# A change to a kernel

A Trainium2 kernel in raw Bass. Each change is traced through the code before it is run; then its result is given, and at the end why.

## The inputs

From the reference program:

~~~python
kernel_name = 'mk_dlrm_tower_d1_rec_r8_1f0086'
~~~

The reference program's inputs, by name, type and shape:

~~~text
r_bottom_output: float32 [2048, 128]
ids: int32 [2048, 26]
tbl_0: float32 [1000, 128]
tbl_1: float32 [1250, 128]
tbl_2: float32 [1250, 128]
tbl_3: float32 [1250, 128]
tbl_4: float32 [1250, 128]
tbl_5: float32 [1250, 128]
tbl_6: float32 [12500, 128]
tbl_7: float32 [1250, 128]
tbl_8: float32 [12500, 128]
tbl_9: float32 [12500, 128]
tbl_10: float32 [125000, 128]
tbl_11: float32 [12500, 128]
tbl_12: float32 [1250, 128]
tbl_13: float32 [1250, 128]
tbl_14: float32 [1250, 128]
tbl_15: float32 [12500, 128]
tbl_16: float32 [1250, 128]
tbl_17: float32 [12500, 128]
tbl_18: float32 [12500, 128]
tbl_19: float32 [1250, 128]
tbl_20: float32 [1000, 128]
tbl_21: float32 [1000, 128]
tbl_22: float32 [12500, 128]
tbl_23: float32 [1250, 128]
tbl_24: float32 [1250, 128]
tbl_25: float32 [1000, 128]
W_top1: float32 [479, 512]
b_top1: float32 [512]
W_top2: float32 [512, 256]
b_top2: float32 [256]
W_top3: float32 [256, 1]
~~~

## The kernel

This version passes the check below. Lines that stand in the diff are not repeated here, as marked.

~~~python
import concourse.bass as bass
from concourse import mybir
from contextlib import ExitStack
BATCH = 2048
D = 128
N_TABLES = 26
N_FEAT = N_TABLES + 1
P = 128
TILES = BATCH // P
PAIR = 2
STEPS = TILES // PAIR
MB = PAIR * P
ROWS_PER_BLOCK = 125
ONE_HOT = {1: 1250, 2: 1250, 3: 1250, 4: 1250, 5: 1250, 0: 1000, 20: 1000, 21: 1000, 25: 1000}
OH = list(ONE_HOT)
# ... lines 16 to 29 stand in the diff
ROWS_PER_K = 9
KT = N_FEAT // ROWS_PER_K
KP = ROWS_PER_K * HALF
# ... lines 33 to 73 stand in the diff
    ALU = mybir.AluOpType
    ctx = ExitStack()
    with ctx:
        def sb(name, shape, dt=fp32):
            return ctx.enter_context(nc.sbuf_tensor(name, shape, dt))
        def ps(name, shape):
            return ctx.enter_context(nc.psum_tensor(name, shape, fp32))
        def sem(name):
            return ctx.enter_context(nc.semaphore(name))
        NG = len(GATHERED)
        ids_sb = sb("ids_sb", [P, TILES, NG], mybir.dt.uint32)
# ... lines 85 to 105 stand in the diff
        table_lo = sb("table_lo", [ROWS_PER_BLOCK, sum(OH_BLOCKS), D], fp32r)
        onehot = [sb(f"onehot{i}", [ROWS_PER_BLOCK, MAX_BLOCKS, MB], fp32r) for i in range(2)]
        ring = [ps(f"ring{i}", [P, GROUP, P]) for i in range(BANKS)]
        row_ids_ps = ps("row_ids_ps", [P, len(BLOCK_KINDS), 512 // len(BLOCK_KINDS)])
# ... lines 110 to 120 stand in the diff
        s_ident = sem("ident_ready")
        s_gz = sem("gram_psum_zeroed")
        s_emb = [[sem(f"gathered_{s}_{j}") for j in range(GROUPS)] for s in range(PAIR)]
        s_hi = sem("table_hi_ready")
        s_lo = sem("table_lo_ready")
        s_oh = sem("onehot_ready")
        s_fill = sem("ring_filled")
        s_free = sem("ring_copied_out")
        s_gram = sem("gram_done")
        s_gT = sem("gram_transposed")
        s_wrap = sem("gram_wrapped")
        s_pack = sem("pairs_packed")
        s_m1 = sem("h1_products")
        s_h1 = sem("h1_ready")
        s_m2 = sem("h2_products")
        s_h2 = sem("h2_biased")
        s_y = sem("y_ready")
# ... lines 138 to 194 stand in the diff
        @block.gpsimd
        def _(pool):
            pool.memset(ident[:, :], 0.0).then_inc(s_id0, 1)
# ... lines 198 to 234 stand in the diff
                    for part in (table_hi, table_lo):
                        last = pe.matmul(out, part[:, OH_AT[m] + b, :], onehot[m % 2][:, b, :],
                                         start=(b == 0 and part is table_hi), stop=(b == n - 1 and part is table_lo))
                last.then_inc(s_fill, 1)
            def transpose_group(step, slot, j):
                entry = ("T", slot, j)
                rows = group_features(j)
                pe.wait_ge(s_emb[slot][j], 16 * len(rows) * (step + 1))
                wait_bank(step, entry)
                for i, (row, _) in enumerate(rows):
# ... lines 245 to 253 stand in the diff
                    pe.wait_ge(s_gT, step * PAIR + slot)
# ... lines 255 to 352 stand in the diff
        def _(act):
            def copy_out(step, entry):
                act.wait_ge(s_fill, filled(step, entry))
                bank = ring[bank_of(entry)]
                if entry[0] == "A":
# ... lines 358 to 503 stand in the diff
    from concourse import mybir as mb
    from concourse.bass_utils import run_bass_kernel_spmd as run
    nc = bacc.Bacc("TRN2", target_bir_lowering=False, num_devices=1)
    arrays = {}
    def dram_in(name, a):
        a = np.ascontiguousarray(a)
        arrays[name] = a
        return nc.dram_tensor(name, a.shape, mb.dt.from_np(a.dtype), kind="ExternalInput").ap()
    n_pairs = N_FEAT * HALF
    pair_row = {pair: i for i, pair in enumerate(zip(*(v.tolist() for v in np.triu_indices(N_FEAT, k=1))))}
    feature = [f + 1 for f in SLOTS]
    order = np.array([pair_row[tuple(sorted((feature[g], feature[(g + 1 + c) % N_FEAT])))]
                      for g in range(N_FEAT) for c in range(HALF)])
    row_ids = np.zeros((ROWS_PER_BLOCK, len(BLOCK_KINDS), MAX_BLOCKS), np.float32)
    for i, n in enumerate(BLOCK_KINDS):
        row_ids[:, i, :n] = np.arange(ROWS_PER_BLOCK * n).reshape(ROWS_PER_BLOCK, n)
    w1 = np.asarray(inputs["W_top1"])
    ids = np.asarray(inputs["ids"])
    by_row = GATHERED + OH[len(OH) - LAST_GATHERED:]
    tables = {f: dram_in(f"tbl_{f}", inputs[f"tbl_{f}"]) for f in range(N_TABLES)}
    args = [
        dram_in("bottom", np.asarray(inputs["r_bottom_output"]).T),
        dram_in("ids", ids[:, by_row].view(np.uint32).reshape(TILES, P, len(by_row)).transpose(1, 0, 2)),
        dram_in("oh_ids", ids[:, OH].reshape(STEPS, MB, len(OH)).transpose(0, 2, 1)),
        [tables[f] for f in by_row],
        [tables[f] for f in OH],
        dram_in("row_ids", row_ids),
        dram_in("w1_pairs", w1[order]),
        dram_in("w1_bottom", w1[n_pairs:]),
        dram_in("b1", np.asarray(inputs["b_top1"]).reshape(NT1, P).T),
        dram_in("w2", inputs["W_top2"]),
        dram_in("b2", np.asarray(inputs["b_top2"]).reshape(1, H2)),
        dram_in("w3", np.asarray(inputs["W_top3"]).reshape(1, H2)),
    ]
    y = nc.dram_tensor("y", (BATCH, 1), mb.dt.float32, kind="ExternalOutput").ap()
    dlrm_tower(nc, *args, y)
    r = run(nc, [arrays], core_ids=[0])
    return r.results[0]["y"]
~~~

## The check

Each version is built for the chip and then run in the instruction-level simulator with its race detector on. The run must end, and the outputs must be finite and agree with the reference within bounds. A version can fail by a data race, a semaphore race, a deadlock, NaN or inf, wrong values, a read of memory that it has not written, or a refusal by the build. The simulator fills memory that was never written with NaN and refuses most reads of bytes that still belong to an earlier tile.

## Change 1, to the kernel above

~~~diff
--- before.py
+++ after.py
@@ -16,14 +16,14 @@
 OH_BLOCKS = [ONE_HOT[f] // ROWS_PER_BLOCK for f in OH]
 MAX_BLOCKS = max(OH_BLOCKS)
 OH_AT = [sum(OH_BLOCKS[:m]) for m in range(len(OH))]
-STAGES = 2
 BLOCK_KINDS = sorted(set(OH_BLOCKS))
+STAGES = 3
 GATHERED = [f for f in range(N_TABLES) if f not in ONE_HOT]
+LAST_GATHERED = 0
 SLOTS = [-1] + GATHERED + OH
 N_ROWS = 1 + len(GATHERED)
 GROUP = 4
 GROUPS = -(-len(GATHERED) // GROUP)
-LAST_GATHERED = 0
 FPAD = 28
 QUAD = 32
 HALF = N_FEAT // 2
@@ -33,41 +33,34 @@
 TROW = N_FEAT + HALF
 H1, H2 = 512, 256
 NT1 = H1 // P
-AHEAD = [("A", m) for m in range(4)]
-READ_AFTER = {j: [4 + j] for j in range(GROUPS)}
-RING_T0 = [e for j in range(GROUPS) for e in [("T", 0, j)] + [("A", m) for m in READ_AFTER.get(j, [])]]
-BEFORE_GRAM, BEFORE_MLP_END = 2, GROUPS - 1
-RING = RING_T0 + [("T", 1, j) for j in range(GROUPS)] + AHEAD[:1] + [("P", 0)] + AHEAD[1:2] + [("P", 1)] + AHEAD[2:]
+NOH = len(OH)
+WIDE = 112
+RING = [("A", 0), ("P", 1), ("A", 1), ("A", 2), ("A", 3)]
+RING += [e for j in range(GROUPS) for e in (("T", 0, j), ("A", 4 + j))]
+RING += [("T", 1, 0), ("T", 1, 1), ("T", 1, 2), ("P", 0), ("T", 1, 3), ("T", 1, 4)]
 ENTRIES = len(RING)
-NOT_IN_LAST = AHEAD
-LAST_RING = [e for e in RING if e not in NOT_IN_LAST]
-LAST_RING[-3:] = [("P", 0), ("T", 1, GROUPS - 1), ("P", 1)]
 BANKS = 3
-BANK = [i % BANKS for i in range(ENTRIES)]
-assert ENTRIES % BANKS != 1
+assert ENTRIES % BANKS == 0 and GROUPS == 5 and NOH == 9
 def group_features(j):
     return [(f - 1, f) for f in range(1 + j * GROUP, min(1 + (j + 1) * GROUP, N_ROWS))]
-def is_last(step):
-    return isinstance(step, int) and step == STEPS - 1
 def bank_of(entry):
-    return BANK[RING.index(entry)]
+    return RING.index(entry) % BANKS
 def filled(step, entry):
-    if isinstance(step, int) and step == 0 and entry in AHEAD:
-        return AHEAD.index(entry) + 1
-    body = step - 1 if entry in AHEAD else step
-    ring = LAST_RING if is_last(body) else RING
-    return len(AHEAD) + ENTRIES * body + ring.index(entry) + 1
-def freed(body, entry):
-    ring = LAST_RING if is_last(body) else RING
-    i = ring.index(entry)
-    ahead_of_it = [k for k in range(i) if bank_of(ring[k]) == bank_of(entry)]
-    if ahead_of_it:
-        before = ahead_of_it[-1]
-    elif isinstance(body, int) and body == 0:
-        return max([n + 1 for n, e in enumerate(AHEAD) if bank_of(e) == bank_of(entry)], default=0)
-    else:
-        before = max(k for k in range(ENTRIES) if BANK[k] == bank_of(entry)) - ENTRIES
-    return len(AHEAD) + ENTRIES * body + before + 1
+    if entry == ("P", 1):
+        return ENTRIES * (step + 1) + 1
+    i = RING.index(entry)
+    if isinstance(step, int) and step == 0 and i == 0:
+        return 1
+    return ENTRIES * step + i
+def freed(step, entry):
+    at = filled(step, entry)
+    if isinstance(step, int) and step == 0 and entry != ("P", 1):
+        i = RING.index(entry)
+        before = [k for k in range(i % BANKS, i, BANKS) if RING[k] != ("P", 1)]
+        return filled(0, RING[before[-1]]) if before else 0
+    return at - BANKS
+def columns(tiles):
+    return slice(tiles[0] * P, (tiles[-1] + 1) * P)
 def dlrm_tower(nc, bottom, ids, oh_ids, tables, oh_tables, row_ids, w1_pairs, w1_bottom, b1, w2, b2, w3, y):
     fp32, fp32r = mybir.dt.float32, mybir.dt.float32r
     ACT = mybir.ActivationFunctionType
@@ -85,21 +78,21 @@
         botT = sb("botT", [D, PAIR, P])
         emb = sb("emb", [P, PAIR, NG, D])
         embT = sb("embT", [D, PAIR, P, FPAD])
-        gramT = sb("gramT", [P, PAIR, N_FEAT + 1, TROW])
-        pairs = sb("pairs", [P, PAIR, KT * KP])
-        pairsT = sb("pairsT", [KP, KT, PAIR, P])
+        gramT = sb("gramT", [P, N_FEAT + 1, TROW])
+        pairs = sb("pairs", [P, KT * KP])
+        pairsT = sb("pairsT", [KP, KT, P])
         w1z_sb = sb("w1z_sb", [KP, KT, H1])
         w1b_sb = sb("w1b_sb", [D, H1])
         w2_sb = sb("w2_sb", [P, NT1, H2])
         w3_sb = sb("w3_sb", [P, H2])
         b1_sb = sb("b1_sb", [P, NT1])
         b2_sb = sb("b2_sb", [P, H2])
-        h1_sb = sb("h1_sb", [P, NT1, MB])
+        h1_sb = sb("h1_sb", [P, NT1, P])
         h2_sb = sb("h2_sb", [P, PAIR, H2])
         y_cols = sb("y_cols", [P, TILES])
         y_rows = sb("y_rows", [TILES, P])
         ident = sb("ident", [P, P])
-        oh_ids_sb = sb("oh_ids_sb", [ROWS_PER_BLOCK, len(OH), MB], mybir.dt.int32)
+        oh_ids_sb = sb("oh_ids_sb", [P, NOH, MB], mybir.dt.int32)
         row_ids_sb = sb("row_ids_sb", [ROWS_PER_BLOCK, len(BLOCK_KINDS), MAX_BLOCKS])
         staged = [sb(f"staged{i}", [ROWS_PER_BLOCK, MAX_BLOCKS, D]) for i in range(STAGES)]
         table_hi = sb("table_hi", [ROWS_PER_BLOCK, sum(OH_BLOCKS), D], fp32r)
@@ -110,11 +103,11 @@
         gram_ps = ps("gram_ps", [P, QUAD, QUAD])
         mlp_ps = [ps(f"mlp_ps{i}", [P, 512]) for i in range(2)]
         s_ids = sem("ids_loaded")
-        s_bot = sem("bottom_loaded")
+        s_bot = [sem(f"bottom_loaded_{s}") for s in range(PAIR)]
         s_bot_in = sem("bottom_in_embT")
         s_const = sem("row_ids_loaded")
         s_const_ps = sem("row_ids_in_psum")
-        s_oh_ids = [sem(f"one_hot_ids_loaded_{m}") for m in range(len(OH))]
+        s_oh_ids = [sem(f"one_hot_ids_loaded_{m}") for m in range(NOH)]
         s_tab = [sem(f"table_staged_{i}") for i in range(STAGES)]
         s_w = sem("weights_loaded")
         s_id0 = sem("ident_zeroed")
@@ -138,57 +131,59 @@
         s_yT = sem("y_transposed")
         s_rows = sem("y_rows_ready")
         s_out = sem("y_stored")
-        def mlp_bank(n, tiles):
-            if tiles == [1]:
-                return gram_ps[:, n * QUAD // 2:(n + 1) * QUAD // 2, :].rearrange("p q g -> p (q g)")
-            return mlp_ps[n][:, :]
-        def columns(tiles):
-            return slice(tiles[0] * P, (tiles[-1] + 1) * P)
-        def of_tile_0(step):
-            return [e for e in RING_T0 if not (is_last(step) and e in NOT_IN_LAST)]
-        def nth(step, m):
-            return len(OH) * step + m + 1
+        def made(step, m):
+            if step == 0 or m > 1:
+                return NOH * step + m + 1
+            return NOH * step + 2 - m
         block = ctx.enter_context(nc.Block())
         @block.sync
         def _(sp):
-            def load_bottom(step):
-                sp.dma_start(botT[:, :, :].rearrange("d s b -> d (s b)"), bottom[:, bass.ds(step * MB, MB)]).then_inc(s_bot, 16)
+            def load_bottom(step, slot):
+                t = step * PAIR + slot
+                sp.dma_start(botT[:, slot, :], bottom[:, t * P:(t + 1) * P]).then_inc(s_bot[slot], 16)
             def load_oh_ids(step, m):
-                sp.dma_start(oh_ids_sb[:, m, :], oh_ids[bass.ds(step, 1), m, :].to_broadcast([ROWS_PER_BLOCK, MB])).then_inc(s_oh_ids[m], 16)
+                sp.dma_start(oh_ids_sb[:, m, :], oh_ids[step:step + 1, m, :].to_broadcast([P, MB])).then_inc(s_oh_ids[m], 16)
             def reload_oh_ids(step, m):
-                sp.wait_ge(s_oh, nth(step - 1, m))
-                load_oh_ids(step, m)
+                if step < STEPS:
+                    sp.wait_ge(s_oh, made(step - 1, m))
+                    load_oh_ids(step, m)
+            def load_table(m):
+                n = OH_BLOCKS[m]
+                rows = oh_tables[m].rearrange("(p n) d -> p n d", n=n)
+                for part in (slice(0, WIDE), slice(WIDE, ROWS_PER_BLOCK)):
+                    sp.dma_start(staged[m % STAGES][part, 0:n, :], rows[part]).then_inc(s_tab[m % STAGES], 16)
             sp.dma_start(ids_sb[:, :, :], ids).then_inc(s_ids, 16)
             sp.dma_start(row_ids_sb[:, :, :], row_ids).then_inc(s_const, 16)
-            for m, n in enumerate(OH_BLOCKS):
+            for m in range(NOH):
                 load_oh_ids(0, m)
                 if m >= STAGES:
                     sp.wait_ge(s_hi, m - STAGES + 1)
                     sp.wait_ge(s_lo, m - STAGES + 1)
-                sp.dma_start(staged[m % STAGES][:, 0:n, :], oh_tables[m].rearrange("(p n) d -> p n d", n=n)).then_inc(s_tab[m % STAGES], 16)
-                if m == 0:
-                    load_bottom(0)
+                load_table(m)
+                if m == 2:
+                    for slot in range(PAIR):
+                        load_bottom(0, slot)
             sp.dma_start(w1z_sb[:, :, :], w1_pairs.rearrange("(k p) n -> p k n", p=KP)).then_inc(s_w, 16)
             sp.dma_start(w1b_sb[:, :], w1_bottom).then_inc(s_w, 16)
             sp.dma_start(w2_sb[:, :, :], w2.rearrange("(k p) n -> p k n", p=P)).then_inc(s_w, 16)
             sp.dma_start(w3_sb[:, :], w3.to_broadcast([P, H2])).then_inc(s_w, 16)
             sp.dma_start(b1_sb[:, :], b1).then_inc(s_w, 16)
             sp.dma_start(b2_sb[:, :], b2.to_broadcast([P, H2])).then_inc(s_w, 16)
-            def loads_of(step):
-                for m in range(len(AHEAD) + 1, len(OH)):
-                    reload_oh_ids(step, m)
-            def reload_bottom(step):
-                sp.wait_ge(s_m1, step * NT1)
-                load_bottom(step)
-            for m in range(len(AHEAD) + 1):
+            for m in (1, 0):
                 reload_oh_ids(1, m)
-            with sp.Fori(1, STEPS - 1) as step:
-                loads_of(step)
-                reload_bottom(step)
-                for m in range(len(AHEAD) + 1):
+            for step in range(STEPS):
+                if step > 0:
+                    sp.wait_ge(s_bot_in, (step - 1) * PAIR + 2)
+                    sp.wait_ge(s_m1, NT1 * ((step - 1) * PAIR + 2))
+                    load_bottom(step, 1)
+                for m in range(2, NOH):
                     reload_oh_ids(step + 1, m)
-            loads_of(STEPS - 1)
-            reload_bottom(STEPS - 1)
+                for m in (1, 0):
+                    reload_oh_ids(step + 2, m)
+                if step + 1 < STEPS:
+                    sp.wait_ge(s_bot_in, step * PAIR + 1)
+                    sp.wait_ge(s_m1, NT1 * (step * PAIR + 1))
+                    load_bottom(step + 1, 0)
             sp.wait_ge(s_rows, 1)
             sp.dma_start(y.rearrange("(t p) o -> t (p o)", p=P), y_rows[:, :]).then_inc(s_out, 16)
             sp.wait_ge(s_out, 16)
@@ -198,37 +193,30 @@
             pool.wait_ge(s_id0, 1)
             pool.affine_select(out=ident[:, :], in_=ident[:, :], compare_op=ALU.not_equal, fill=1.0,
                                base=0, pattern=[[-1, P]], channel_multiplier=1).then_inc(s_ident, 1)
-            def gather(step, slot):
-                for j in range(GROUPS):
-                    if step > 0:
-                        pool.wait_ge(s_fill, filled(step - 1, ("T", slot, j)))
-                    for row, _ in group_features(j):
-                        pool.indirect_dma_start(
-                            out=emb[:, slot, row, :], out_offset=None, in_=tables[row],
-                            in_offset=bass.IndirectOffsetOnAxis(ap=ids_sb[:, step * PAIR + slot, row:row + 1], axis=0),
-                        ).then_inc(s_emb[slot][j], 16)
             pool.wait_ge(s_ids, 16)
             for step in range(STEPS):
                 for slot in range(PAIR):
-                    gather(step, slot)
+                    for j in range(GROUPS):
+                        if step > 0:
+                            pool.wait_ge(s_fill, filled(step - 1, ("T", slot, j)))
+                        for row, _ in group_features(j):
+                            pool.indirect_dma_start(
+                                out=emb[:, slot, row, :], out_offset=None, in_=tables[row],
+                                in_offset=bass.IndirectOffsetOnAxis(ap=ids_sb[:, step * PAIR + slot, row:row + 1], axis=0),
+                            ).then_inc(s_emb[slot][j], 16)
         @block.tensor
         def _(pe):
-            def wait_bank(body, entry):
-                n = freed(body, entry)
+            def wait_bank(step, entry):
+                n = freed(step, entry)
                 if not (isinstance(n, int) and n == 0):
                     pe.wait_ge(s_free, n)
-            def read_table(step, body, m, first=False):
+            def read_table(step, m, first):
                 entry = ("A", m)
-                pe.wait_ge(s_oh, nth(step, m))
+                pe.wait_ge(s_oh, m + 1 if first else NOH * step + max(m + 1, 2))
                 if first:
+                    pe.wait_ge(s_hi, m + 1)
                     pe.wait_ge(s_lo, m + 1)
-                    pe.wait_ge(s_hi, m + 1)
-                if body is not None:
-                    wait_bank(body, entry)
-                else:
-                    before = [k for k in range(m) if bank_of(("A", k)) == bank_of(entry)]
-                    if before:
-                        pe.wait_ge(s_free, before[-1] + 1)
+                wait_bank(step, entry)
                 out = ring[bank_of(entry)][:, 0:PAIR, :].rearrange("p s b -> p (s b)")
                 n = OH_BLOCKS[m]
                 for b in range(n):
@@ -245,9 +233,8 @@
                     last = pe.transpose(ring[bank_of(entry)][:, i, :], emb[:, slot, row, :], ident[:, :])
                 last.then_inc(s_fill, 1)
             def gram(step, slot, first):
-                pe.wait_ge(s_free, filled(step, of_tile_0(step)[-1] if slot == 0 else ("T", 1, GROUPS - 1)))
-                if slot == 0:
-                    pe.wait_ge(s_bot_in, step + 1)
+                pe.wait_ge(s_free, filled(step, ("A", NOH - 1) if slot == 0 else ("T", 1, GROUPS - 1)))
+                pe.wait_ge(s_bot_in, step * PAIR + slot + 1)
                 if first and slot == 0:
                     pe.wait_ge(s_gz, 1)
                 else:
@@ -255,98 +242,80 @@
                 for q in range(QUAD):
                     for s in range(P // QUAD):
                         e = embT[:, slot, s * QUAD + q, 0:N_FEAT]
-                        last = pe.matmul(gram_ps[s * QUAD:s * QUAD + N_FEAT, q, 0:N_FEAT], e, e,
-                                         start=True, stop=True)
+                        last = pe.matmul(gram_ps[s * QUAD:s * QUAD + N_FEAT, q, 0:N_FEAT], e, e, start=True, stop=True)
                 last.then_inc(s_gram, 1)
             def transpose_pairs(step, slot):
                 entry = ("P", slot)
                 pe.wait_ge(s_pack, step * PAIR + slot + 1)
                 wait_bank(step, entry)
                 for k in range(KT):
-                    last = pe.transpose(ring[bank_of(entry)][0:KP, k, :], pairs[:, slot, k * KP:(k + 1) * KP], ident[:, :])
+                    last = pe.transpose(ring[bank_of(entry)][0:KP, k, :], pairs[:, k * KP:(k + 1) * KP], ident[:, :])
                 last.then_inc(s_fill, 1)
-            def h1_products(p, n, tiles, pairs_in=None, h2_before=None):
-                at = slice(tiles[0], tiles[-1] + 1)
-                for m in [0, 1] if n == 0 else [n] if n > 1 else []:
-                    if m >= 2:
-                        pe.wait_ge(s_h1, p * NT1 + m - 1)
-                    elif h2_before is not None:
-                        pe.wait_ge(s_h2, h2_before - 1 + m)
-                    pe.matmul(mlp_bank(m % 2, tiles)[:, 0:P * len(tiles)], w1b_sb[:, m * P:(m + 1) * P],
-                              botT[:, at, :].rearrange("d s b -> d (s b)"), start=True, stop=False)
-                if n == 0:
-                    pe.wait_ge(s_free, pairs_in)
+            def h1_bottom(step, slot, n):
+                pe.matmul(mlp_ps[n % 2][:, 0:P], w1b_sb[:, n * P:(n + 1) * P], botT[:, slot, :], start=True, stop=False)
+            def h1_pairs(n):
                 for k in range(KT):
-                    last = pe.matmul(mlp_bank(n % 2, tiles)[:, 0:P * len(tiles)], w1z_sb[:, k, n * P:(n + 1) * P],
-                                     pairsT[:, k, at, :].rearrange("p s b -> p (s b)"), start=False, stop=(k == KT - 1))
+                    last = pe.matmul(mlp_ps[n % 2][:, 0:P], w1z_sb[:, k, n * P:(n + 1) * P], pairsT[:, k, :],
+                                     start=False, stop=(k == KT - 1))
                 last.then_inc(s_m1, 1)
-            def h2_products(p, tile, tiles):
-                bank = mlp_bank(tile - tiles[0], tiles)
+            def h1_begin(step, slot, before):
+                if before:
+                    pe.wait_ge(s_h2, step * PAIR + slot)
+                h1_bottom(step, slot, 0)
+                h1_bottom(step, slot, 1)
+                pe.wait_ge(s_free, filled(step, ("P", slot)))
+                h1_pairs(0)
+                h1_pairs(1)
+            def h1_end(step, slot):
+                for n in range(2, NT1):
+                    pe.wait_ge(s_h1, NT1 * (step * PAIR + slot) + n - 1)
+                    h1_bottom(step, slot, n)
+                    h1_pairs(n)
+            def h2_products(step, slot):
+                t = step * PAIR + slot
                 for k in range(NT1):
-                    if tile == tiles[0] and k == 0:
-                        pe.wait_ge(s_h1, (p + 1) * NT1 - 1)
-                    if tile == tiles[0] and k == NT1 - 1:
-                        pe.wait_ge(s_h1, (p + 1) * NT1)
-                    last = pe.matmul(bank[:, 0:H2], h1_sb[:, k, columns([tile])], w2_sb[:, k, :],
-                                     start=(k == 0), stop=(k == NT1 - 1))
+                    if k == 0:
+                        pe.wait_ge(s_h1, NT1 * t + NT1 - 1)
+                    if k == NT1 - 1:
+                        pe.wait_ge(s_h1, NT1 * t + NT1)
+                    last = pe.matmul(mlp_ps[0][:, 0:H2], h1_sb[:, k, :], w2_sb[:, k, :], start=(k == 0), stop=(k == NT1 - 1))
                 last.then_inc(s_m2, 1)
-            both = [0, 1]
-            def first_tile(step, first):
-                entries = of_tile_0(step)
-                for entry in entries:
-                    if entry == entries[-1] and not first:
-                        h2_products(step - 1, 0, both)
-                    if entry[0] == "T":
-                        transpose_group(step, 0, entry[2])
-                    else:
-                        read_table(step, step, entry[1], first)
-                for j in range(BEFORE_GRAM):
-                    transpose_group(step, 1, j)
+            def step_of(step, first):
+                read_table(step, 0, first)
+                if not first:
+                    transpose_pairs(step - 1, 1)
+                read_table(step, 1, first)
+                if not first:
+                    h1_begin(step - 1, 1, True)
+                    h1_end(step - 1, 1)
+                read_table(step, 2, first)
+                read_table(step, 3, first)
+                for j in range(GROUPS):
+                    transpose_group(step, 0, j)
+                    read_table(step, 4 + j, first)
+                transpose_group(step, 1, 0)
+                transpose_group(step, 1, 1)
                 gram(step, 0, first)
-                for j in range(BEFORE_GRAM, BEFORE_MLP_END):
-                    transpose_group(step, 1, j)
-            def step_of(step, first):
-                first_tile(step, first)
-                if not first:
-                    h2_products(step - 1, 1, both)
-                for j in range(BEFORE_MLP_END, GROUPS):
-                    transpose_group(step, 1, j)
-                read_table(step + 1, step, 0)
-                gram(step, 1, first)
-                transpose_pairs(step, 0)
-                read_table(step + 1, step, 1)
-                transpose_pairs(step, 1)
+                transpose_group(step, 1, 2)
                 if first:
                     pe.wait_ge(s_w, 16 * 6)
-                h1_products(step, 0, both, filled(step, ("P", 1)), None if first else step * PAIR)
-                h1_products(step, 1, both)
-                read_table(step + 1, step, 2)
-                h1_products(step, 2, both)
-                h1_products(step, 3, both)
-                read_table(step + 1, step, 3)
-            def last_step(step):
-                first_tile(step, False)
-                h2_products(step - 1, 1, both)
+                else:
+                    h2_products(step - 1, 1)
                 transpose_pairs(step, 0)
-                h1_products(step, 0, [0], filled(step, ("P", 0)), step * PAIR)
-                h1_products(step, 1, [0])
-                for j in range(BEFORE_MLP_END, GROUPS):
-                    transpose_group(step, 1, j)
-                h1_products(step, 2, [0])
-                gram(step, 1, False)
-                h1_products(step, 3, [0])
-                h2_products(step, 0, [0])
-                transpose_pairs(step, 1)
-                for n in range(NT1):
-                    h1_products(step + 1, n, [1], filled(step, ("P", 1)))
-                h2_products(step + 1, 1, [1])
+                transpose_group(step, 1, 3)
+                h1_begin(step, 0, not first)
+                transpose_group(step, 1, 4)
+                h1_end(step, 0)
+                gram(step, 1, first)
+                h2_products(step, 0)
             pe.wait_ge(s_ident, 1)
-            for m in range(len(AHEAD)):
-                read_table(0, None, m, True)
             step_of(0, True)
-            with pe.Fori(1, STEPS - 1) as step:
+            with pe.Fori(1, STEPS) as step:
                 step_of(step, False)
-            last_step(STEPS - 1)
+            transpose_pairs(STEPS - 1, 1)
+            h1_begin(STEPS - 1, 1, True)
+            h1_end(STEPS - 1, 1)
+            h2_products(STEPS - 1, 1)
             pe.wait_ge(s_y, TILES)
             pe.transpose(mlp_ps[1][0:TILES, 0:P], y_cols[:, :], ident[:, :]).then_inc(s_yT, 1)
         @block.scalar
@@ -358,146 +327,123 @@
                     out, src = embT[:, :, :, N_ROWS + entry[1]], bank[:, 0:PAIR, :]
                 elif entry[0] == "T":
                     rows = group_features(entry[2])
-                    n = len(rows)
-                    at = rows[0][1]
+                    at, n = rows[0][1], len(rows)
                     out, src = embT[:, entry[1], :, at:at + n], bank[:, 0:n, :].rearrange("p f b -> p b f")
                 else:
-                    out, src = pairsT[:, :, entry[1], :], bank[0:KP, 0:KT, :]
+                    out, src = pairsT[:, :, :], bank[0:KP, 0:KT, :]
                 nc.scalar.copy(out, src).then_inc(s_free, 1)
             def pack_pairs(step, slot):
                 t = step * PAIR + slot
                 act.wait_ge(s_gT, t + 1)
-                nc.scalar.copy(gramT[:, slot, HALF + 1:N_FEAT, N_FEAT:TROW],
-                               gramT[:, slot, HALF + 1:N_FEAT, 0:HALF]).then_inc(s_wrap, 1)
+                nc.scalar.copy(gramT[:, HALF + 1:N_FEAT, N_FEAT:TROW], gramT[:, HALF + 1:N_FEAT, 0:HALF]).then_inc(s_wrap, 1)
                 act.wait_ge(s_wrap, t + 1)
-                skew = gramT[:, slot, :, :].rearrange("p g f -> p (g f)")[:, 1:1 + N_FEAT * (TROW + 1)]
-                nc.scalar.copy(pairs[:, slot, :].rearrange("p (g c) -> p g c", c=HALF),
+                skew = gramT[:, :, :].rearrange("p g f -> p (g f)")[:, 1:1 + N_FEAT * (TROW + 1)]
+                nc.scalar.copy(pairs[:, :].rearrange("p (g c) -> p g c", c=HALF),
                                skew.rearrange("p (g c) -> p g c", c=TROW + 1)[:, :, 0:HALF]).then_inc(s_pack, 1)
-            def h1_relu(p, n, tiles):
-                act.wait_ge(s_m1, p * NT1 + n + 1)
-                nc.scalar.activation(h1_sb[:, n, columns(tiles)], mlp_bank(n % 2, tiles)[:, 0:P * len(tiles)], ACT.Relu,
-                                     bias=b1_sb[:, n:n + 1]).then_inc(s_h1, 1)
-            both = [0, 1]
-            def bottom_in(step):
-                act.wait_ge(s_bot, 16 * (step + 1))
-                nc.scalar.copy(embT[:, :, :, 0], botT[:, :, :]).then_inc(s_bot_in, 1)
-            def first_tile(step, first):
-                bottom_in(step)
-                for entry in of_tile_0(step):
-                    copy_out(step, entry)
-                for j in range(BEFORE_MLP_END):
-                    copy_out(step, ("T", 1, j))
-            def step_of(step, first):
-                first_tile(step, first)
-                for j in range(BEFORE_MLP_END, GROUPS):
-                    copy_out(step, ("T", 1, j))
-                pack_pairs(step, 0)
-                pack_pairs(step, 1)
-                copy_out(step + 1, ("A", 0))
-                copy_out(step, ("P", 0))
-                copy_out(step + 1, ("A", 1))
-                copy_out(step, ("P", 1))
-                if first:
-                    act.wait_ge(s_w, 16 * 6)
-                h1_relu(step, 0, both)
-                h1_relu(step, 1, both)
-                copy_out(step + 1, ("A", 2))
-                h1_relu(step, 2, both)
-                h1_relu(step, 3, both)
-                copy_out(step + 1, ("A", 3))
-            def last_step(step):
-                first_tile(step, False)
+            def h1_relu(step, slot, n):
+                act.wait_ge(s_m1, NT1 * (step * PAIR + slot) + n + 1)
+                nc.scalar.activation(h1_sb[:, n, :], mlp_ps[n % 2][:, 0:P], ACT.Relu, bias=b1_sb[:, n:n + 1]).then_inc(s_h1, 1)
+            def bottom_in(step, slot):
+                act.wait_ge(s_bot[slot], 16 * (step + 1))
+                nc.scalar.copy(embT[:, slot, :, 0], botT[:, slot, :]).then_inc(s_bot_in, 1)
+            def step_of(step):
+                if step > 0:
+                    act.wait_ge(s_gram, step * PAIR)
+                    pack_pairs(step - 1, 1)
+                copy_out(step, ("A", 0))
+                if step > 0:
+                    copy_out(step - 1, ("P", 1))
+                copy_out(step, ("A", 1))
+                if step > 0:
+                    for n in range(NT1):
+                        h1_relu(step - 1, 1, n)
+                bottom_in(step, 0)
+                copy_out(step, ("A", 2))
+                copy_out(step, ("A", 3))
+                for j in range(GROUPS):
+                    copy_out(step, ("T", 0, j))
+                    copy_out(step, ("A", 4 + j))
+                bottom_in(step, 1)
+                copy_out(step, ("T", 1, 0))
+                copy_out(step, ("T", 1, 1))
+                copy_out(step, ("T", 1, 2))
                 pack_pairs(step, 0)
                 copy_out(step, ("P", 0))
-                h1_relu(step, 0, [0])
-                h1_relu(step, 1, [0])
-                for j in range(BEFORE_MLP_END, GROUPS):
-                    copy_out(step, ("T", 1, j))
-                h1_relu(step, 2, [0])
-                h1_relu(step, 3, [0])
-                pack_pairs(step, 1)
-                copy_out(step, ("P", 1))
-                for n in range(NT1):
-                    h1_relu(step + 1, n, [1])
+                copy_out(step, ("T", 1, 3))
+                if step == 0:
+                    act.wait_ge(s_w, 16 * 6)
+                h1_relu(step, 0, 0)
+                h1_relu(step, 0, 1)
+                copy_out(step, ("T", 1, 4))
+                h1_relu(step, 0, 2)
+                h1_relu(step, 0, 3)
             for m, n in enumerate(OH_BLOCKS):
-                act.wait_ge(s_tab[m % STAGES], 16 * (m // STAGES + 1))
+                act.wait_ge(s_tab[m % STAGES], 32 * (m // STAGES + 1))
                 nc.scalar.copy(table_hi[:, OH_AT[m]:OH_AT[m] + n, :], staged[m % STAGES][:, 0:n, :]).then_inc(s_hi, 1)
-                if m + 1 >= STAGES and m + 1 - STAGES < len(AHEAD):
-                    copy_out(0, ("A", m + 1 - STAGES))
-            step_of(0, True)
-            with act.Fori(1, STEPS - 1) as step:
-                step_of(step, False)
-            last_step(STEPS - 1)
+            for step in range(STEPS):
+                step_of(step)
+            pack_pairs(STEPS - 1, 1)
+            copy_out(STEPS - 1, ("P", 1))
+            for n in range(NT1):
+                h1_relu(STEPS - 1, 1, n)
             act.wait_ge(s_yT, 1)
             nc.scalar.copy(y_rows[:, :], mlp_ps[1][0:TILES, 0:P]).then_inc(s_rows, 1)
         @block.vector
         def _(dve):
-            def make_onehot(step, m, first=False):
+            def make_onehot(step, m):
                 n = OH_BLOCKS[m]
                 dve.wait_ge(s_oh_ids[m], 16 * (step + 1))
-                if not (first and m < 2):
-                    before = (step, m - 2) if m >= 2 else (step - 1, max(k for k in range(len(OH)) if k % 2 == m % 2))
-                    dve.wait_ge(s_fill, filled(before[0], ("A", before[1])))
+                if m >= 2:
+                    dve.wait_ge(s_fill, filled(step, ("A", m - 2)))
+                elif step > 0:
+                    dve.wait_ge(s_fill, filled(step - 1, ("A", max(k for k in range(NOH) if k % 2 == m % 2))))
                 rows = row_ids_ps[0:ROWS_PER_BLOCK, BLOCK_KINDS.index(n), 0:n]
                 nc.vector.tensor_tensor(
                     out=onehot[m % 2][:, 0:n, :],
-                    in0=oh_ids_sb[:, m, :].unsqueeze(1).to_broadcast([ROWS_PER_BLOCK, n, MB]),
+                    in0=oh_ids_sb[0:ROWS_PER_BLOCK, m, :].unsqueeze(1).to_broadcast([ROWS_PER_BLOCK, n, MB]),
                     in1=rows.unsqueeze(2).to_broadcast([ROWS_PER_BLOCK, n, MB]),
                     op=ALU.is_equal).then_inc(s_oh, 1)
+            def split_lo(m):
+                n = OH_BLOCKS[m]
+                dve.wait_ge(s_tab[m % STAGES], 32 * (m // STAGES + 1))
+                dve.wait_ge(s_hi, m + 1)
+                nc.vector.tensor_tensor(out=table_lo[:, OH_AT[m]:OH_AT[m] + n, :], in0=staged[m % STAGES][:, 0:n, :],
+                                        in1=table_hi[:, OH_AT[m]:OH_AT[m] + n, :].bitcast(fp32), op=ALU.subtract).then_inc(s_lo, 1)
             def transpose_gram(step, slot):
                 t = step * PAIR + slot
                 dve.wait_ge(s_gram, t + 1)
-                nc.vector.transpose(gramT[:, slot, 0:N_FEAT, 0:QUAD],
-                                    gram_ps[:, :, 0:N_FEAT].rearrange("p q g -> p g q")).then_inc(s_gT, 1)
-            def y_of(step, slot, tiles):
+                if t > 0:
+                    dve.wait_ge(s_pack, t)
+                nc.vector.transpose(gramT[:, 0:N_FEAT, 0:QUAD], gram_ps[:, :, 0:N_FEAT].rearrange("p q g -> p g q")).then_inc(s_gT, 1)
+            def y_of(step, slot):
                 t = step * PAIR + slot
                 dve.wait_ge(s_m2, t + 1)
-                nc.vector.tensor_tensor(out=h2_sb[:, slot, :], in0=mlp_bank(slot - tiles[0], tiles)[:, 0:H2],
-                                        in1=b2_sb[:, :], op=ALU.add).then_inc(s_h2, 1)
+                nc.vector.tensor_tensor(out=h2_sb[:, slot, :], in0=mlp_ps[0][:, 0:H2], in1=b2_sb[:, :], op=ALU.add).then_inc(s_h2, 1)
                 dve.wait_ge(s_h2, t + 1)
                 nc.vector.scalar_tensor_tensor(out=h2_sb[:, slot, :], in0=h2_sb[:, slot, :], scalar=0.0, in1=w3_sb[:, :],
-                                               op0=ALU.max, op1=ALU.mult, accum_out=y_cols[:, bass.ds(t, 1)]).then_inc(s_y, 1)
-            both = [0, 1]
-            def step_of(step, first):
-                if not first:
-                    for m in range(len(AHEAD) + 1, len(OH)):
-                        make_onehot(step, m)
-                    y_of(step - 1, 0, both)
-                make_onehot(step + 1, 0)
-                transpose_gram(step, 0)
-                make_onehot(step + 1, 1)
-                if not first:
-                    y_of(step - 1, 1, both)
-                transpose_gram(step, 1)
-                for m in range(2, len(AHEAD) + 1):
-                    make_onehot(step + 1, m)
-            def last_step(step):
-                for m in range(len(AHEAD) + 1, len(OH)):
-                    make_onehot(step, m)
-                y_of(step - 1, 0, both)
-                transpose_gram(step, 0)
-                y_of(step - 1, 1, both)
-                transpose_gram(step, 1)
-                y_of(step, 0, [0])
-                y_of(step, 1, [1])
-            def split_lo(m):
-                n = OH_BLOCKS[m]
-                dve.wait_ge(s_tab[m % STAGES], 16 * (m // STAGES + 1))
-                dve.wait_ge(s_hi, m + 1)
-                nc.vector.tensor_tensor(out=table_lo[:, OH_AT[m]:OH_AT[m] + n, :], in0=staged[m % STAGES][:, 0:n, :],
-                                        in1=table_hi[:, OH_AT[m]:OH_AT[m] + n, :].bitcast(fp32), op=ALU.subtract).then_inc(s_lo, 1)
+                                               op0=ALU.max, op1=ALU.mult, accum_out=y_cols[:, t:t + 1]).then_inc(s_y, 1)
             nc.vector.memset(gram_ps[:, :, :], 0.0).then_inc(s_gz, 1)
             dve.wait_ge(s_const, 16)
             nc.vector.tensor_copy(row_ids_ps[0:ROWS_PER_BLOCK, :, 0:MAX_BLOCKS], row_ids_sb[:, :, :]).then_inc(s_const_ps, 1)
             dve.wait_ge(s_const_ps, 1)
-            for m in range(len(OH)):
-                make_onehot(0, m, True)
+            for m in range(NOH):
+                make_onehot(0, m)
                 split_lo(m)
-            step_of(0, True)
             dve.wait_ge(s_w, 16 * 6)
-            with dve.Fori(1, STEPS - 1) as step:
-                step_of(step, False)
-            last_step(STEPS - 1)
+            for step in range(STEPS):
+                if step > 0:
+                    for m in range(2, NOH):
+                        make_onehot(step, m)
+                if step + 1 < STEPS:
+                    make_onehot(step + 1, 1)
+                transpose_gram(step, 0)
+                if step + 1 < STEPS:
+                    make_onehot(step + 1, 0)
+                if step > 0:
+                    y_of(step - 1, 1)
+                transpose_gram(step, 1)
+                y_of(step, 0)
+            y_of(STEPS - 1, 1)
 def kernel(**inputs):
     import numpy as np
     import concourse.bacc as bacc
~~~

### Trace

1. The hunks, in order.
- Constants: `STAGES` goes from 2 to 3. `RING` is rewritten to 21 entries over 3 banks, with new `filled` and `freed`.
- Buffers: `gramT`, `pairs`, `pairsT` and `h1_sb` lose their slot dimension. `oh_ids_sb` grows to 128 partitions. A third `staged` buffer appears.
- Semaphores: `s_bot` becomes one per slot, and `nth` becomes `made`.
- Sync queue: tables load as two DMAs (rows 0–111 and 112–124), bottom loads are per tile, and the loop is unrolled.
- GpSimd: the gathers are inlined.
- TensorE: ring order, per-tile MLP in `mlp_ps`, `Fori(1, STEPS)`, and a tail for the last tile.
- ScalarE: new order. The `copy_out(0, ("A", ...))` inside the table-split loop is removed.
- VectorE: new order and a `s_pack` wait in `transpose_gram`.

2. Space. The third `staged` adds 10·128·4 = 5120 bytes per partition. The saved slots are 28·40·4 = 4480 (`gramT`), 351·4 = 1404 (`pairs`), 3·128·4 = 1536 (`pairsT`) and 4·128·4 = 2048 (`h1_sb`), so the total shrinks.

3. Ring numbering. The indices are A0=0, P1=1, A1=2, A2=3, A3=4, T00=5, A4=6, and so on to A8=14, T10=15, T11=16, T12=17, P0=18, T13=19, T14=20.
- Step 0 issues 20 fills (no P1): A0 is fill 1, A1 is 2, A2 is 3, T14 is 20.
- In step 1, A0 gives 21 and `filled(0, ("P", 1))` gives 22. PE issues `read_table(step, 0)`, then `transpose_pairs(step - 1, 1)`, so these agree.
- A middle step also agrees: `freed` is the count minus 3, and the bank equals the count modulo 3.

4. Step 0 of `freed`. A0: empty list, 0. A1 (index 2): empty, 0. A2 (index 3): the list holds index 0, so `filled(0, A0)` = 1. A3 (index 4): its only predecessor is P1, excluded, so 0. T00: A1, so 2. The bank protection is right, and it makes PE's A2 wait for `s_free` ≥ 1.

5. Who supplies that first `s_free`? ScalarE now starts with `for m, n in enumerate(OH_BLOCKS)`, which holds only the wait on `s_tab` and the copy to `table_hi`. The removed lines had `copy_out(0, ("A", m + 1 - STAGES))` inside this loop. Now the first `copy_out(step, ("A", 0))` is in `step_of(0)`, after all nine table copies. So `s_free` stays 0 until ScalarE has copied table 8.

6. Can ScalarE reach table 8? The sync queue, for m ≥ 3, runs `sp.wait_ge(s_hi, m - STAGES + 1)` and `sp.wait_ge(s_lo, m - STAGES + 1)` before `load_table(m)`. Table 3 needs `s_lo` ≥ 1, table 6 needs 4, table 7 needs 5, table 8 needs 6.

7. How far does `s_lo` get? VectorE runs `make_onehot(0, m)` then `split_lo(m)` for m = 0 to 8, in order.
- m=0 and m=1: no `s_fill` wait. `s_lo` reaches 2.
- PE issues A0 (`s_oh` ≥ 1, `s_hi` ≥ 1, `s_lo` ≥ 1, no bank wait), so `s_fill` = 1; then A1, also without a bank wait, so `s_fill` = 2.
- m=2 waits `filled(0, A0)` = 1 and passes. `s_lo` = 3.
- m=3 waits `filled(0, A1)` = 2 and passes. `s_lo` = 4.
- m=4 waits `filled(0, A2)` = 3. PE stands at A2 on `s_free` ≥ 1, which is 0.

8. Closing the cycle. With `s_lo` = 4 the sync queue loads tables 3 to 6 and stops at table 7 on `s_lo` ≥ 5. ScalarE copies tables 0 to 6 and stops at table 7: `s_tab[1]` must reach 32·3 = 96, and tables 1 and 4 gave 64. VectorE waits for A2, PE for ScalarE's first copy-out, ScalarE for table 7, sync for VectorE's fifth split.

Does any other instruction raise one of these counters? `s_free` comes only from `copy_out`, `s_lo` only from `split_lo`, and the `s_fill` producers sit behind A2 in PE's program. PE's reorder concerns weight loads only; the Trainium skill's TensorE page says matmuls start in program order, so A3 cannot go ahead, and it would leave `s_fill` for A2's wait ambiguous in any case. The cycle holds on every schedule, at startup.

9. The tail, separately. Total fills are 20 + 7·21 = 167 through T14 of step 7. The last `transpose_pairs(STEPS - 1, 1)` makes 168, because there is no A0 of step 8. But `filled(7, ("P", 1))` = 21·8 + 1 = 169, and it is used in `copy_out(STEPS - 1, ("P", 1))` with no special case for the last step. ScalarE would wait for 169 while `s_fill` stays at 168. This is a second hang, at the end, independent of the first.

10. Remaining places, briefly.
- One-hot counts: `made(1, 1)` = 10 and `made(1, 0)` = 11 match VectorE's order; PE waits for 11 at A0 of step 1, which covers both.
- `pairs` and `pairsT`: `pack_pairs(step, 0)` follows `copy_out(step - 1, ("P", 1))`, whose fill wait proves the transposes have read `pairs`. `pairsT` is rewritten only after ScalarE's last relu of the previous tile, which waited for the final `s_m1`.
- `gramT`: `dve.wait_ge(s_pack, t)` orders the rewrite after the pack.
- `mlp_ps[0]`: `h1_begin` waits for `s_h2` of the tile before, closing the read in `y_of`.
- `embT`: `act.wait_ge(s_gram, step * PAIR)` precedes step's writes, so both earlier grams are done.
- `botT` reloads wait on both `s_bot_in` and `s_m1`.
- The two table DMAs sharing `s_tab` are waited at the full 32, and a slot's next pair waits for `s_hi` and `s_lo`.
No race was found before the startup cycle.

11. Forecast. The startup cycle among the sync queue, ScalarE, VectorE and PE is certain and comes first, before any of step 0's ring banks is emptied. The unmet 169 in the tail would stop the run even without it. The version should hang.

Verdict before the run: it deadlocks (chance of passing: 2 in 100).

### Result

The version deadlocked.

~~~text
DeadlockException: Deadlock detected!
simulate(): machine quiescent with 53 timeline(s) still parked — deadlock:
  core 0 I-1219: parked on SemWait { wait: SyncWait { sync_type: semaphore, id: 136, ant_name: Some("ring_copied_out"), wait_mode: sem_ge_imm, wait_value: Some(1), wait_reg: None }, receive_overhead_ns: 29 }
  core 0 I-1236: parked on 
~~~

## Trying a fix

Steps 5 to 8 found it: `ring_copied_out` at 1 is TensorE's A2 wait for ScalarE's first copy-out; the next parked entry is cut. Step 9's tail count of 169 against 168 needs mending too, while `freed` for that entry must remain 166.

~~~diff
--- before.py
+++ after.py
@@ -48,5 +48,5 @@
 def filled(step, entry):
     if entry == ("P", 1):
-        return ENTRIES * (step + 1) + 1
+        return ENTRIES * (step + 1) + (0 if isinstance(step, int) and step == STEPS - 1 else 1)
     i = RING.index(entry)
     if isinstance(step, int) and step == 0 and i == 0:
@@ -54,4 +54,6 @@
     return ENTRIES * step + i
 def freed(step, entry):
+    if entry == ("P", 1):
+        return filled(step, ("T", 1, 3))
     at = filled(step, entry)
     if isinstance(step, int) and step == 0 and entry != ("P", 1):
@@ -351,5 +353,5 @@
                     act.wait_ge(s_gram, step * PAIR)
                     pack_pairs(step - 1, 1)
-                copy_out(step, ("A", 0))
+                    copy_out(step, ("A", 0))
                 if step > 0:
                     copy_out(step - 1, ("P", 1))
@@ -381,4 +383,6 @@
                 act.wait_ge(s_tab[m % STAGES], 32 * (m // STAGES + 1))
                 nc.scalar.copy(table_hi[:, OH_AT[m]:OH_AT[m] + n, :], staged[m % STAGES][:, 0:n, :]).then_inc(s_hi, 1)
+                if m == STAGES - 1:
+                    copy_out(0, ("A", 0))
             for step in range(STEPS):
                 step_of(step)
~~~

Copying A0 out after table 2 lets A2 and A3 fill, so one-hots 4 and 5 and splits up to `s_lo` 6 release tables 7 and 8. Step 0 skips its second A0 copy, keeping 20 copy-outs. The tail now waits for 168 fills and copy-outs, while its bank wait stays at T13's 166. Buffer space is unchanged. An ordering fault hidden by the early hang is the remaining risk, though the recounted waits look consistent. Chance of passing: 88 in 100.

The patched version passed the check.

The run confirms that the patched version ends and passes; it was not run on a chip. The patch cures both faults, with no hunk tested alone. It adds no wait. A1 to A3 still leave the ring only after table 8's copy, so TensorE stands at T00 on `s_free` ≥ 2 until then. The kernel before change 1 copied A1 to A3 out inside the table loop too.

## Why change 1 failed

The rule comes from the code: a wait hangs when only an engine that is itself blocked on the waiter, directly or through other engines, can raise its counter. Before the change, `copy_out(0, ("A", m + 1 - STAGES))` protected the table loop by draining A0 to A3 between copies. For the tail, a wait must not exceed the increments issued; before, `LAST_RING` gave the last step its own numbering.

A chip would hang too. The Trainium skill's page on debugging hangs lists an unsatisfiable set of semaphore waits as a usual kernel-level cause.

The trace in hindsight. The forecast was right. Steps 5 to 8 decided it, and they hold.

Step 9's second hang was never reached in the failing run, since startup stops first, but its count holds: 20 + 147 + 1 = 168 fills against 169 waited. The patched version mends it in the same patch: `filled` now gives 168 for the last P1, while `freed` keeps 166, T13's count in that bank. No run shows the tail hang by itself. The message settles the startup cycle through the wait value 1; it is cut off before naming the other parked waits. Step 10's clearances rest on code; the patched version keeps those lines and passed. No deciding step rested on left-out lines.

To carry over. When a change moves consumer copies out of a startup loop that also feeds a staged load, run the semaphore counts of all engines through the first trips. When a ring entry is issued one step late, also compare the last step's waited count with the fills actually issued.
